# Layer-0 attention output accumulator: one PSUM bank per batch for both query tiles, plus small clean-ups in a fused two-layer cross-attention and MoE kernel

A Trainium2 kernel in Tile, reviewed for correctness before it was run.

## The reference

~~~python
import numpy as np
import jax
import jax.numpy as jnp
def _softmax(x, axis=-1):
    return jax.nn.softmax(x, axis=axis)
def _gelu(x):
    return jax.nn.gelu(x, approximate=True)
def _silu(x):
    return jax.nn.silu(x)
def _sigmoid(x):
    return jax.nn.sigmoid(x)
def _layernorm(x, axis=-1, eps=1e-05):
    m = jnp.mean(x, axis=axis, keepdims=True)
    v = jnp.var(x, axis=axis, keepdims=True)
    return (x - m) / jnp.sqrt(v + eps)
def _scatter_add(tgt, idx, src, axis=0):
    return tgt.at[idx].add(src)
def _segment_sum(src, seg, n):
    return jax.ops.segment_sum(src, seg, n)
kernel_name = 'mk_xattn_ffn_d2_seqx_r8_7acc7f'
def setup_inputs(seed: int=0):
    np.random.seed(seed)
    _w = jnp.asarray
    def _rec_inputs():
        import jax
        import jax.numpy as jnp
        _rk = jax.random.key(seed)
        x = -0.0002928 + 1 * jax.random.normal(jax.random.fold_in(_rk, 1), (8, 256, 128), jnp.float32)
        _lenS = 256 - jax.random.randint(jax.random.fold_in(_rk, 7), (8,), 0, max(1, 256 // 4) + 1, jnp.int32)
        _lenS2 = 256 - jax.random.randint(jax.random.fold_in(_rk, 8), (8,), 0, max(1, 256 // 4) + 1, jnp.int32)
        _ctx_1024P = jax.random.normal(jax.random.fold_in(_rk, 11), (8, 16, 128), jnp.float32)
        _ctx_1024c = jax.random.dirichlet(jax.random.fold_in(_rk, 511), 0.3 * jnp.ones((16,), jnp.float32), (8, 256))
        _ctx_1024t = jnp.einsum('bsk,bkd->bsd', _ctx_1024c, _ctx_1024P)
        _ctx_1024t = _ctx_1024t * jax.lax.rsqrt(jnp.mean(jnp.square(_ctx_1024t)) + 1e-12) * 0.953939
        ctx_1024 = -1.39393e-06 + 0.999914 * (_ctx_1024t + 0.3 * jax.random.normal(jax.random.fold_in(_rk, 611), (8, 256, 128), jnp.float32))
        _validS = jnp.arange(256)[None, :] < _lenS[:, None]
        _validS2 = jnp.arange(256)[None, :] < _lenS2[:, None]
        _causal = jnp.tril(jnp.ones((256, 256), dtype=bool))
        mask_Bx16xS2_ik1 = jnp.where(jnp.broadcast_to(_validS2[:, None, :], (8, 16, 256)), 1, 0).astype(jnp.int32)
        return (x, ctx_1024, mask_Bx16xS2_ik1)
    x, ctx_1024, mask_Bx16xS2_ik1 = _rec_inputs()
    def _L0_xattn_setup():
        import jax, jax.numpy as jnp
        import numpy as np
        D_MODEL = 128
        NUM_HEADS = 16
        D_K = D_MODEL // NUM_HEADS
        NEG = -1000000000.0
        def _split_heads(x, B, L):
            return x.reshape(B, L, NUM_HEADS, D_K).transpose(0, 2, 1, 3)
        key = jax.random.key(seed)
        ks = jax.random.split(key, 12)
        B, L = (2, 256)
        s = 1.0 / np.sqrt(D_MODEL)
        inp = {'query': jax.random.normal(ks[0], (B, L, D_MODEL), jnp.float32), 'key': jax.random.normal(ks[1], (B, L, D_MODEL), jnp.float32), 'value': jax.random.normal(ks[2], (B, L, D_MODEL), jnp.float32), 'hash_q': jax.random.randint(ks[3], (B, NUM_HEADS, L), 0, 2, jnp.int32), 'hash_k': jax.random.randint(ks[4], (B, NUM_HEADS, L), 0, 2, jnp.int32), 'Wq': jax.random.normal(ks[5], (D_MODEL, D_MODEL), jnp.float32) * s, 'bq': jnp.zeros((D_MODEL,), jnp.float32), 'Wk': jax.random.normal(ks[6], (D_MODEL, D_MODEL), jnp.float32) * s, 'bk': jnp.zeros((D_MODEL,), jnp.float32), 'Wv': jax.random.normal(ks[7], (D_MODEL, D_MODEL), jnp.float32) * s, 'bv': jnp.zeros((D_MODEL,), jnp.float32)}
        return inp
    _L0_xattn_all = _L0_xattn_setup()
    _L0_xattn_in = {k: v for k, v in _L0_xattn_all.items() if k in ('Wq', 'bq', 'Wk', 'bk', 'Wv', 'bv')}
    del _L0_xattn_all
    def _L0_ffn_setup():
        import jax, jax.numpy as jnp
        import numpy as np
        N_EMBD = 128
        NUM_EXPERTS = 8
        TOP_K = 2
        D_FF = 4 * N_EMBD
        B, S = (4, 256)
        key = jax.random.key(seed)
        ks = jax.random.split(key, 7)
        scale = lambda fan_in: 1.0 / np.sqrt(fan_in)
        x = jax.random.normal(ks[0], (B, S, N_EMBD), dtype=jnp.float32)
        W_router = jax.random.normal(ks[1], (N_EMBD, NUM_EXPERTS), dtype=jnp.float32) * scale(N_EMBD)
        b_router = jnp.zeros((NUM_EXPERTS,), dtype=jnp.float32)
        W1 = jax.random.normal(ks[2], (NUM_EXPERTS, N_EMBD, D_FF), dtype=jnp.float32) * scale(N_EMBD)
        b1 = jnp.zeros((NUM_EXPERTS, D_FF), dtype=jnp.float32)
        W2 = jax.random.normal(ks[3], (NUM_EXPERTS, D_FF, N_EMBD), dtype=jnp.float32) * scale(D_FF)
        b2 = jnpp = jnp.zeros((NUM_EXPERTS, N_EMBD), dtype=jnp.float32)
        return {'x': x, 'W_router': W_router, 'b_router': b_router, 'W1': W1, 'b1': b1, 'W2': W2, 'b2': b2}
    _L0_ffn_all = _L0_ffn_setup()
    _L0_ffn_in = {k: v for k, v in _L0_ffn_all.items() if k in ('W_router', 'b_router', 'W1', 'b1', 'W2', 'b2')}
    del _L0_ffn_all
    def _L1_xattn_setup():
        import math
        import jax, jax.numpy as jnp
        import numpy as np
        H = 16
        D_MODEL = 128
        D_K = 64
        D_V = 64
        key = jax.random.key(seed)
        ks = jax.random.split(key, 7)
        b, n = (2, 256)
        scale = 1.0 / math.sqrt(D_MODEL)
        return {'q': jax.random.normal(ks[0], (b, n, D_MODEL), jnp.float32), 'k': jax.random.normal(ks[1], (b, n, D_MODEL), jnp.float32), 'v': jax.random.normal(ks[2], (b, n, D_MODEL), jnp.float32), 'w_q': jax.random.normal(ks[3], (H * D_K, D_MODEL), jnp.float32) * scale, 'w_k': jax.random.normal(ks[4], (H * D_K, D_MODEL), jnp.float32) * scale, 'w_v': jax.random.normal(ks[5], (H * D_V, D_MODEL), jnp.float32) * scale, 'w_o': jax.random.normal(ks[6], (D_MODEL, H * D_V), jnp.float32) * scale}
    _L1_xattn_all = _L1_xattn_setup()
    _L1_xattn_in = {k: v for k, v in _L1_xattn_all.items() if k in ('w_q', 'w_k', 'w_v', 'w_o')}
    del _L1_xattn_all
    def _L1_ffn_setup():
        import jax, jax.numpy as jnp
        import numpy as np
        DIM = 128
        HID = 352
        E = 8
        TOPK = 2
        key = jax.random.key(seed)
        ks = jax.random.split(key, 5)
        x = jax.random.normal(ks[0], (4, 256, DIM), dtype=jnp.float32)
        W_gate = jax.random.normal(ks[1], (DIM, E), dtype=jnp.float32) * 0.02
        Wg = jax.random.normal(ks[2], (E, DIM, HID), dtype=jnp.float32) * 0.02
        Wu = jax.random.normal(ks[3], (E, DIM, HID), dtype=jnp.float32) * 0.02
        Wd = jax.random.normal(ks[4], (E, HID, DIM), dtype=jnp.float32) * 0.02
        return {'x': x, 'W_gate': W_gate, 'Wg': Wg, 'Wu': Wu, 'Wd': Wd}
    _L1_ffn_all = _L1_ffn_setup()
    _L1_ffn_in = {k: v for k, v in _L1_ffn_all.items() if k in ('W_gate', 'Wg', 'Wu', 'Wd')}
    del _L1_ffn_all
    return {'x': x, 'ctx_1024': ctx_1024, 'mask_Bx16xS2_ik1': mask_Bx16xS2_ik1, 'L0_xattn_Wq': _L0_xattn_in['Wq'], 'L0_xattn_bq': _L0_xattn_in['bq'], 'L0_xattn_Wk': _L0_xattn_in['Wk'], 'L0_xattn_bk': _L0_xattn_in['bk'], 'L0_xattn_Wv': _L0_xattn_in['Wv'], 'L0_xattn_bv': _L0_xattn_in['bv'], 'L0_ffn_W_router': _L0_ffn_in['W_router'], 'L0_ffn_b_router': _L0_ffn_in['b_router'], 'L0_ffn_W1': _L0_ffn_in['W1'], 'L0_ffn_b1': _L0_ffn_in['b1'], 'L0_ffn_W2': _L0_ffn_in['W2'], 'L0_ffn_b2': _L0_ffn_in['b2'], 'L1_xattn_w_q': _L1_xattn_in['w_q'], 'L1_xattn_w_k': _L1_xattn_in['w_k'], 'L1_xattn_w_v': _L1_xattn_in['w_v'], 'L1_xattn_w_o': _L1_xattn_in['w_o'], 'L1_ffn_W_gate': _L1_ffn_in['W_gate'], 'L1_ffn_Wg': _L1_ffn_in['Wg'], 'L1_ffn_Wu': _L1_ffn_in['Wu'], 'L1_ffn_Wd': _L1_ffn_in['Wd']}
def reference(x, ctx_1024, mask_Bx16xS2_ik1, L0_xattn_Wq, L0_xattn_bq, L0_xattn_Wk, L0_xattn_bk, L0_xattn_Wv, L0_xattn_bv, L0_ffn_W_router, L0_ffn_b_router, L0_ffn_W1, L0_ffn_b1, L0_ffn_W2, L0_ffn_b2, L1_xattn_w_q, L1_xattn_w_k, L1_xattn_w_v, L1_xattn_w_o, L1_ffn_W_gate, L1_ffn_Wg, L1_ffn_Wu, L1_ffn_Wd):
    import jax
    import jax.numpy as jnp
    def _L0_xattn_ref(query, key, value, hash_q, hash_k, Wq, bq, Wk, bk, Wv, bv):
        import jax, jax.numpy as jnp
        import numpy as np
        D_MODEL = 128
        NUM_HEADS = 16
        D_K = D_MODEL // NUM_HEADS
        NEG = -1000000000.0
        def _split_heads(x, B, L):
            return x.reshape(B, L, NUM_HEADS, D_K).transpose(0, 2, 1, 3)
        B, Lq, _ = query.shape
        Lk = key.shape[1]
        q = _split_heads(query @ Wq.T + bq, B, Lq)
        k = _split_heads(key @ Wk.T + bk, B, Lk)
        v = _split_heads(value @ Wv.T + bv, B, Lk)
        scores = jnp.einsum('bhqd,bhkd->bhqk', q, k) / jnp.sqrt(jnp.float32(D_K))
        mask = (hash_q[:, :, :, None] != hash_k[:, :, None, :]).astype(scores.dtype) * NEG
        attn = jax.nn.softmax(scores + mask, axis=-1)
        out = jnp.einsum('bhqk,bhkd->bhqd', attn, v)
        return out.transpose(0, 2, 1, 3).reshape(B, Lq, D_MODEL)
    def _L0_ffn_ref(x, W_router, b_router, W1, b1, W2, b2):
        import jax, jax.numpy as jnp
        import numpy as np
        N_EMBD = 128
        NUM_EXPERTS = 8
        TOP_K = 2
        D_FF = 4 * N_EMBD
        B, S = (4, 256)
        Bv, Sv, D = x.shape
        flat_x = x.reshape(-1, D)
        T = flat_x.shape[0]
        logits = flat_x @ W_router + b_router
        top_vals, top_idx = jax.lax.top_k(logits, TOP_K)
        neg_inf = jnp.full_like(logits, -jnp.inf)
        sparse_logits = neg_inf.at[jnp.arange(T)[:, None], top_idx].set(top_vals)
        router_weights = jax.nn.softmax(sparse_logits, axis=-1)
        final_output = jnp.zeros_like(flat_x)
        for e in range(NUM_EXPERTS):
            expert_mask = jnp.any(top_idx == e, axis=-1)
            h = jax.nn.relu(flat_x @ W1[e] + b1[e])
            y = h @ W2[e] + b2[e]
            w = router_weights[:, e] * expert_mask.astype(x.dtype)
            final_output = final_output + y * w[:, None]
        return final_output.reshape(Bv, Sv, D)
    def _L1_xattn_ref(q, k, v, w_q, w_k, w_v, w_o):
        import math
        import jax, jax.numpy as jnp
        import numpy as np
        H = 16
        D_MODEL = 128
        D_K = 64
        D_V = 64
        b, n, _ = q.shape
        qh = (q @ w_q.T).reshape(b, n, H, D_K).transpose(0, 2, 1, 3)
        kh = (k @ w_k.T).reshape(b, n, H, D_K).transpose(0, 2, 1, 3)
        vh = (v @ w_v.T).reshape(b, n, H, D_V).transpose(0, 2, 1, 3)
        scores = jnp.einsum('bhid,bhjd->bhij', qh, kh) / math.sqrt(D_K)
        causal = jnp.tril(jnp.ones((n, n), dtype=bool))
        scores = jnp.where(causal[None, None], scores, -jnp.inf)
        attn = jax.nn.softmax(scores, axis=-1)
        out = jnp.einsum('bhij,bhjd->bhid', attn, vh)
        out = out.transpose(0, 2, 1, 3).reshape(b, n, H * D_V)
        return out @ w_o.T
    def _L1_ffn_ref(x, W_gate, Wg, Wu, Wd):
        import jax, jax.numpy as jnp
        import numpy as np
        DIM = 128
        HID = 352
        E = 8
        TOPK = 2
        B, T, D = x.shape
        xf = x.reshape(-1, D)
        N = xf.shape[0]
        logits = xf @ W_gate
        w, idx = jax.lax.top_k(logits, TOPK)
        w = jax.nn.softmax(w, axis=-1)
        cw = jnp.zeros((N, E), dtype=x.dtype).at[jnp.arange(N)[:, None], idx].add(w)
        out = jnp.zeros_like(xf)
        for e in range(E):
            h = jax.nn.silu(xf @ Wg[e]) * (xf @ Wu[e])
            out = out + h @ Wd[e] * cw[:, e:e + 1]
        return out.reshape(B, T, D)
    x = x + _L0_xattn_ref(_layernorm(x, axis=-1), ctx_1024, ctx_1024, mask_Bx16xS2_ik1, mask_Bx16xS2_ik1, L0_xattn_Wq, L0_xattn_bq, L0_xattn_Wk, L0_xattn_bk, L0_xattn_Wv, L0_xattn_bv)
    x = x + _L0_ffn_ref(_layernorm(x, axis=-1), L0_ffn_W_router, L0_ffn_b_router, L0_ffn_W1, L0_ffn_b1, L0_ffn_W2, L0_ffn_b2)
    x = x + _L1_xattn_ref(_layernorm(x, axis=-1), ctx_1024, ctx_1024, L1_xattn_w_q, L1_xattn_w_k, L1_xattn_w_v, L1_xattn_w_o)
    x = x + _L1_ffn_ref(_layernorm(x, axis=-1), L1_ffn_W_gate, L1_ffn_Wg, L1_ffn_Wu, L1_ffn_Wd)
    return x
_drawn_inputs = setup_inputs
def setup_inputs(seed=0):
    import zlib
    import numpy as np
    out = dict(_drawn_inputs(seed))
    spreads = {'L0_xattn_bq': (0.0, 0.1),
     'L0_xattn_bk': (0.0, 0.8),
     'L0_xattn_bv': (0.0, 0.1),
     'L0_ffn_b_router': (0.0, 0.1),
     'L0_ffn_b1': (0.0, 0.269),
     'L0_ffn_b2': (0.0, 0.1)}
    factors = {'L1_ffn_W_gate': 8.0, 'L1_ffn_Wg': 8.0, 'L1_ffn_Wu': 8.0, 'L1_ffn_Wd': 8.0}
    for name, (base, spread) in spreads.items():
        noise = np.random.default_rng([zlib.crc32(name.encode()), seed]).standard_normal(out[name].shape)
        drawn = base * np.exp(spread * noise) if base else spread * noise
        out[name] = jnp.asarray(drawn.astype(out[name].dtype))
    for name, factor in factors.items():
        out[name] = (out[name] * factor).astype(out[name].dtype)
    return out
~~~

## The kernel before

This version deadlocked:

~~~text
DeadlockException: Deadlock detected!
Tile v0_2_1237 (needed by I-1238, InstMemset from kernel.py::214) is waiting for a slot of tag 'v0' of pool 'kv' (bufs=2); all of that tag's slots are held by v0_0_243, v0_1_720.
Tile o0_0_1_398 (needed by I-399, InstMatmult from kernel.py::267) is waiting for a slot of tag 'pv' of pool 'ps' (bufs=1); all of that tag's slots are held by o0_0_0_289.
Tile pT0_1_0_3_464 (needed by I-465, InstTensorCopy from kernel.py::162) is waiting for a slot of tag 'pT' of pool 'wk' (bufs=3); all of that tag's slots are held by pT0_1_0_0_380, pT0_1_0_1_408, pT0_1_0_2_435.
Tile pt0_0_1_1_513 (needed by I-514, InstMatmult from kernel.py::254) is waiting for a slot of tag 'pt' of pool 'ps' (bufs=2); all of that tag's slots are held by pt0_0_1_0_486, pt0_1_0_3_459.
Tile pr0_1_1_0_577 (needed by I-583, InstActivation from kernel.py::190) is waiting for a slot of tag 'pr' of pool 'wk' (bufs=3); all of that tag's slots are held by pr0_0_1_1_496, pr0_0_1_2_523, pr0_0_1_3_550.
Tile ns0_1_1_2_0_639 (needed by I-641, InstCustomDveAnt from kernel.py::185) is waiting for a slot of tag 'ns' of pool 'wk' (bufs=4); all of that tag's slots are held by ns0_1_1_0_0_580, ns0_1_1_0_1_586, ns0_1_1_1_0_612, ns0_1_1_1_1_618.
Tile mk0_1_1_3_1_670 (needed by I-671, InstTensorScalarPtr from kernel.py::243) is waiting for a slot of tag 'mk' of pool 'wk' (bufs=3); all of that tag's slots are held by mk0_1_1_2_0_637, mk0_1_1_2_1_643, mk0_1_1_3_0_664.
[cut]
~~~

~~~python
import math
from contextlib import ExitStack
import concourse.bass as bass
import concourse.tile as tile
from concourse import mybir
from concourse.bass import ts
from concourse.masks import make_identity
from concourse._compat import with_exitstack
F32 = mybir.dt.float32
I32 = mybir.dt.int32
AF = mybir.ActivationFunctionType
ALU = mybir.AluOpType
AX = mybir.AxisListType
P = 128
B = 8
S = 256
QT = S // P
D = 128
H = 16
DK0 = 8
DK1 = 64
E = 8
FF0 = 512
FF1 = 352
G = 512
GT = G // P
NG = B * S // G
NEG = -1.0e9
HUGE = 1.0e30
EPS = 1e-5
CH0 = [(c * P, P) for c in range(FF0 // P)]
CH1 = [(c, min(P, FF1 - c)) for c in range(0, FF1, P)]
@with_exitstack
def kernel_body(
    ctx: ExitStack,
    tc: tile.TileContext,
    x: bass.AP,
    ctxT: bass.AP,
    hash_k: bass.AP,
    hash_q: bass.AP,
    wq0: bass.AP,
    wk0: bass.AP,
    bq0: bass.AP,
    bk0: bass.AP,
    wv0: bass.AP,
    bv0: bass.AP,
    wr0: bass.AP,
    br0: bass.AP,
    w1: bass.AP,
    b1: bass.AP,
    w2: bass.AP,
    b2: bass.AP,
    wq1: bass.AP,
    wk1: bass.AP,
    wv1: bass.AP,
    wo1: bass.AP,
    wr1: bass.AP,
    wg: bass.AP,
    wu: bass.AP,
    wd: bass.AP,
    out: bass.AP,
):
    nc = tc.nc
    cst = ctx.enter_context(tc.tile_pool(name="cst", bufs=1))
    wp = ctx.enter_context(tc.tile_pool(name="wp", bufs=1))
    xp = ctx.enter_context(tc.tile_pool(name="xp", bufs=1))
    kv = ctx.enter_context(tc.tile_pool(name="kv", bufs=2))
    wk = ctx.enter_context(tc.tile_pool(name="wk", bufs=2))
    sm = ctx.enter_context(tc.tile_pool(name="sm", bufs=3))
    ps = ctx.enter_context(tc.tile_pool(name="ps", bufs=2, space=bass.MemoryType.PSUM))
    def bank(tag, name, bufs=2):
        return ps.tile([P, 512], F32, tag=tag, name=name, bufs=bufs)
    def load(shape, src, name, dt=F32, pool=None, tag=None):
        t = (pool or cst).tile(shape, dt, tag=tag or name, name=name)
        nc.sync.dma_start(out=t, in_=src)
        return t
    xt = [xp.tile([P, D], F32, tag=f"x{i}", name=f"x{i}") for i in range(B * QT)]
    ct = [xp.tile([P, S], F32, tag=f"c{b}", name=f"c{b}") for b in range(B)]
    def load_tokens(b):
        for i in range(b * QT, (b + 1) * QT):
            nc.sync.dma_start(out=xt[i], in_=x[ts(i, P), :])
        nc.sync.dma_start(out=ct[b], in_=ctxT[:, ts(b, S)])
    hks = {}
    def load_hash(b, half):
        if b < B:
            t = wk.tile([P, H // 2, S], I32, tag="hk", name=f"hk{b}_{half}")
            row = hash_k[b : b + 1, ts(half, H // 2 * S)]
            nc.sync.dma_start(
                out=t.rearrange("p h s -> p (h s)"), in_=row.partition_broadcast(P)
                if False else row.to_broadcast([P, H // 2 * S]),
            )
            hks[b, half] = t
    load_tokens(0)
    wq0_sb = load([P, 4, P], wq0, "wq0")
    wk0_sb = load([P, 4, P], wk0, "wk0")
    bq0_sb = load([P, 4], bq0, "bq0")
    bk0_sb = load([P, 4], bk0, "bk0")
    wv0_sb = load([P, D], wv0, "wv0")
    bv0_sb = load([P, D], bv0.to_broadcast([P, D]), "bv0")
    hq_sb = load([P, B * QT * H], hash_q, "hq", dt=I32)
    load_hash(0, 0)
    load_hash(0, 1)
    load_tokens(1)
    wr0_sb = load([P, E], wr0, "wr0")
    br0_sb = load([P, E], br0.to_broadcast([P, E]), "br0")
    b1_sb = load([P, E * len(CH0)], b1, "b1")
    b2_sb = load([E, D], b2, "b2")
    w1_sb = wp.tile([P, E, FF0], F32, tag="wa", name="w1")
    w2_sb = wp.tile([P, E, len(CH0), D], F32, tag="wb", name="w2")
    for e in range(E):
        nc.sync.dma_start(out=w1_sb[:, e, :], in_=w1[e])
        nc.sync.dma_start(out=w2_sb[:, e], in_=w2[e].rearrange("(c p) d -> p c d", p=P))
    for b in range(2, B):
        load_tokens(b)
    wq1_sb = load([P, H * DK1], wq1, "wq1")
    wk1_sb = load([P, H * DK1], wk1, "wk1")
    wv1_sb = load([P, H * DK1], wv1, "wv1")
    wo1_sb = load([P, H * DK1 // P, D], wo1.rearrange("(c p) d -> p c d", p=P), "wo1")
    wr1_sb = load([P, E], wr1, "wr1")
    ident = cst.tile([P, P], F32, tag="ident", name="ident")
    make_identity(nc, ident)
    sel = cst.tile([E, E, P], F32, tag="sel", name="sel")
    nc.vector.tensor_copy(sel, ident[:E, :E].unsqueeze(2).to_broadcast([E, E, P]))
    tri = cst.tile([P, S], F32, tag="tri", name="tri")
    nc.gpsimd.memset(tri, 0.0)
    nc.gpsimd.affine_select(
        out=tri[:, P:], in_=tri[:, P:], pattern=[[-1, P]], compare_op=ALU.is_ge,
        fill=-HUGE, base=0, channel_multiplier=1,
    )
    mhalf = cst.tile([P, GT], F32, tag="mhalf", name="mhalf")
    nc.gpsimd.memset(mhalf, -0.5)
    rev = cst.tile([P, GT, E], F32, tag="rev", name="rev")
    for e in range(E):
        nc.gpsimd.memset(rev[:, :, e : e + 1], float(E - e))
    def norm_T(tiles, name):
        n = len(tiles)
        mv = sm.tile([P, GT, 2], F32, tag="mv", name=f"mv{name}")
        for i, t in enumerate(tiles):
            st = sm.tile([P, 6], F32, tag="st", name=f"st{name}_{i}")
            nc.vector.bn_stats(out=st, in_=t)
            nc.vector.bn_aggr(out=mv[:, i, :], in_=st)
        ve = sm.tile([P, GT], F32, tag="ve", name=f"ve{name}")
        nc.vector.tensor_scalar(ve[:, :n], mv[:, :n, 1], EPS, None, ALU.add)
        rs = sm.tile([P, GT], F32, tag="rs", name=f"rs{name}")
        nc.gpsimd.tensor_tensor(rs[:, :n], ve[:, :n], mhalf[:, :n], ALU.pow)
        pt = bank("pt", f"np{name}")
        for i, t in enumerate(tiles):
            xn = sm.tile([P, D], F32, tag="xn", name=f"xn{name}_{i}")
            nc.vector.tensor_scalar(
                xn, t, mv[:, i, 0:1], rs[:, i : i + 1], ALU.subtract, ALU.mult
            )
            nc.tensor.transpose(pt[:, ts(i, P)], xn, ident)
        xnT = wk.tile([P, n * P], F32, tag=f"xnT{n}", name=f"xnT{name}")
        nc.scalar.copy(xnT, pt[:, : n * P])
        return xnT
    evacs = [0]
    def evac(dst, src):
        evacs[0] += 1
        if evacs[0] % 2:
            nc.scalar.copy(dst, src)
        else:
            nc.vector.tensor_copy(dst, src)
    def pipeline(items):
        live = []
        for it in items:
            if callable(it):
                it()
                continue
            live.append(list(it))
            for st in list(live):
                st.pop(0)()
                if not st:
                    live.remove(st)
            yield
        while live:
            for st in list(live):
                st.pop(0)()
                if not st:
                    live.remove(st)
            yield
    def softmax_row(sc, add, pr, rowsum, name):
        n = sc.shape[-1]
        ns = wk.tile([P, S], F32, tag="ns", name=f"ns{name}", bufs=4)
        nm = sm.tile([P, 1], F32, tag="nm", name=f"nm{name}", bufs=6)
        nc.vector.tensor_tensor_reduce(
            out=ns[:, :n], in0=sc, in1=add, scale=-1.0, scalar=3.0e38,
            op0=ALU.add, op1=ALU.min, accum_out=nm,
        )
        if rowsum is None:
            nc.scalar.activation(pr, ns[:, :n], AF.Exp, bias=nm, scale=-1.0)
        else:
            nc.scalar.activation(pr, ns[:, :n], AF.Exp, bias=nm, scale=-1.0, accum_out=rowsum)
    def attn0(b):
        c = {}
        def prep():
            xnT = norm_T(xt[b * QT : (b + 1) * QT], f"a{b}")
            qT = kv.tile([P, 4, S], F32, tag="q0", name=f"q0_{b}")
            kT = kv.tile([P, 4, S], F32, tag="k0", name=f"k0_{b}")
            for g in range(0, 4, 2):
                pq = bank("pt", f"pq0_{b}_{g}")
                pk = bank("sc", f"pk0_{b}_{g}")
                for i in range(2):
                    nc.tensor.matmul(pq[:, ts(i, S)], lhsT=wq0_sb[:, g + i, :], rhs=xnT, start=True, stop=True)
                    nc.tensor.matmul(pk[:, ts(i, S)], lhsT=wk0_sb[:, g + i, :], rhs=ct[b], start=True, stop=True)
                for i in range(2):
                    nc.vector.tensor_scalar(
                        qT[:, g + i, :], pq[:, ts(i, S)], bq0_sb[:, g + i : g + i + 1],
                        1.0 / math.sqrt(DK0), ALU.add, ALU.mult,
                    )
                    nc.scalar.activation(
                        kT[:, g + i, :], pk[:, ts(i, S)], AF.Identity, bias=bk0_sb[:, g + i : g + i + 1]
                    )
            v = kv.tile([P, QT, H, DK0 + 1], F32, tag="v0", name=f"v0_{b}")
            nc.gpsimd.memset(v, 1.0)
            pv = bank("pt", f"pvp0_{b}")
            for t in range(QT):
                nc.tensor.matmul(pv[:, ts(t, D)], lhsT=ct[b][:, ts(t, P)], rhs=wv0_sb, start=True, stop=True)
            for t in range(QT):
                nc.vector.tensor_tensor(
                    v[:, t, :, :DK0],
                    pv[:, ts(t, D)].rearrange("p (h d) -> p h d", d=DK0),
                    bv0_sb.rearrange("p (h d) -> p h d", d=DK0),
                    ALU.add,
                )
            c.update(qT=qT, kT=kT, v=v)
        def unit(qt, half, j):
            u = f"{b}_{qt}_{half}_{j}"
            heads = [(2 * half + i, 4 * (2 * half + i) + j) for i in range(2)]
            rows = slice(32 * j, 32 * j + DK0)
            def scores():
                if j == 0 and half == 0:
                    c["o", qt] = None
                sc = bank("sc", f"sc{u}").rearrange("p (h s) -> p h s", s=S)
                for i, (g, h) in enumerate(heads):
                    nc.tensor.matmul(
                        sc[:, i, :], lhsT=c["qT"][rows, g, ts(qt, P)], rhs=c["kT"][rows, g, :],
                        start=True, stop=True,
                    )
                pr = wk.tile([P, 2, S], F32, tag="pr", name=f"pr{u}", bufs=3)
                for i, (g, h) in enumerate(heads):
                    mk = wk.tile([P, S], F32, tag="mk", name=f"mk{u}_{i}", bufs=3)
                    k = (b * QT + qt) * H + h
                    nc.vector.tensor_scalar(
                        mk, hks[b, half][:, h - half * H // 2, :], hq_sb[:, k : k + 1],
                        NEG, ALU.not_equal, ALU.mult,
                    )
                    softmax_row(sc[:, i, :], mk, pr[:, i, :], None, f"{u}_{i}")
                c[u] = pr
            def flip():
                pr = c[u]
                pt = bank("pt", f"pt{u}")
                for i in range(2):
                    for t in range(QT):
                        nc.tensor.transpose(pt[:, ts(QT * i + t, P)], pr[:, i, ts(t, P)], ident)
                pT = wk.tile([P, 2 * QT, P], F32, tag="pT", name=f"pT{u}", bufs=3)
                evac(pT.rearrange("p a q -> p (a q)"), pt)
                c[u] = pT
            def values():
                pT = c.pop(u)
                if c.get(("o", qt)) is None:
                    c["o", qt] = bank("pv", f"o0_{b}_{qt}", bufs=1)[:, : H * (DK0 + 1)].rearrange(
                        "p (h d) -> p h d", d=DK0 + 1
                    )
                o = c["o", qt]
                for i, (g, h) in enumerate(heads):
                    for t in range(QT):
                        nc.tensor.matmul(
                            o[:, h, :], lhsT=pT[:, QT * i + t, :], rhs=c["v"][:, t, h, :],
                            start=(t == 0), stop=(t == QT - 1),
                        )
                if half == 1 and j == 3:
                    rd = sm.tile([P, H], F32, tag="rd", name=f"rd{u}")
                    nc.vector.reciprocal(rd, o[:, :, DK0])
                    on = sm.tile([P, H, DK0], F32, tag="on", name=f"on{u}")
                    nc.vector.tensor_tensor(
                        on, o[:, :, :DK0], rd.unsqueeze(2).to_broadcast([P, H, DK0]), ALU.mult
                    )
                    xi = xt[b * QT + qt]
                    nc.vector.tensor_tensor(xi, xi, on.rearrange("p h d -> p (h d)"), ALU.add)
            return scores, flip, values
        yield prep
        for half in range(2):
            for qt in range(QT):
                for j in range(4):
                    yield unit(qt, half, j)
            yield lambda half=half: load_hash(b + 1, half)
    def attn1(b):
        c = {}
        NC = H * DK1 // P // 2
        def norm():
            c["xnT"] = norm_T(xt[b * QT : (b + 1) * QT], f"b{b}")
        def prep(hf):
            qT = kv.tile([P, NC, S], F32, tag="q1", name=f"q1_{b}_{hf}")
            kT = kv.tile([P, NC, S], F32, tag="k1", name=f"k1_{b}_{hf}")
            v = kv.tile([P, QT, NC * P], F32, tag="v1", name=f"v1_{b}_{hf}")
            for w in range(0, NC, 2):
                pq = bank("pt", f"pq1_{b}_{hf}_{w}")
                pk = bank("sc", f"pk1_{b}_{hf}_{w}")
                for i in range(2):
                    cols = ts(hf * NC + w + i, P)
                    nc.tensor.matmul(pq[:, ts(i, S)], lhsT=wq1_sb[:, cols], rhs=c["xnT"], start=True, stop=True)
                    nc.tensor.matmul(pk[:, ts(i, S)], lhsT=wk1_sb[:, cols], rhs=ct[b], start=True, stop=True)
                nc.vector.tensor_scalar(
                    qT[:, w : w + 2, :].rearrange("p c s -> p (c s)"), pq,
                    1.0 / math.sqrt(DK1), None, ALU.mult,
                )
                nc.scalar.copy(kT[:, w : w + 2, :].rearrange("p c s -> p (c s)"), pk)
            for t in range(QT):
                pv = bank("pt", f"pvp1_{b}_{hf}_{t}")
                nc.tensor.matmul(
                    pv, lhsT=ct[b][:, ts(t, P)], rhs=wv1_sb[:, ts(hf, NC * P)], start=True, stop=True
                )
                evac(v[:, t, :], pv)
            c["kq", hf] = (qT, kT, v)
        def unit(hf, qt, r, w, n):
            u = f"{b}_{hf}_{qt}_{r}_{w}"
            rows = slice(DK1 * r, DK1 * (r + 1))
            nk = qt + 1
            first, last = (r, w) == (0, 0), r == 1 and w + n == NC
            def scores():
                qT, kT, v = c["kq", hf]
                if first:
                    c["sum", hf, qt] = sm.tile([P, 2 * NC], F32, tag="sum", name=f"sum{u}")
                sc = bank("sc", f"sd{u}").rearrange("p (h s) -> p h s", h=n)
                for i in range(n):
                    nc.tensor.matmul(
                        sc[:, i, :], lhsT=qT[rows, w + i, ts(qt, P)], rhs=kT[rows, w + i, : nk * P],
                        start=True, stop=True,
                    )
                pr = wk.tile([P, n, nk * P], F32, tag="pr", name=f"ps{u}", bufs=3)
                for i in range(n):
                    h = 2 * (w + i) + r
                    softmax_row(
                        sc[:, i, :], tri[:, (QT - nk) * P :], pr[:, i, :],
                        c["sum", hf, qt][:, h : h + 1], f"d{u}_{i}",
                    )
                c[u] = pr
            def flip():
                pr = c[u]
                pt = bank("pt", f"pd{u}")
                for i in range(n):
                    for t in range(nk):
                        nc.tensor.transpose(pt[:, ts(nk * i + t, P)], pr[:, i, ts(t, P)], ident)
                pT = wk.tile([P, n * nk, P], F32, tag="pT", name=f"pU{u}", bufs=3)
                evac(pT.rearrange("p a q -> p (a q)"), pt)
                c[u] = pT
            def values():
                pT = c.pop(u)
                v = c["kq", hf][2]
                if first:
                    c["o", hf, qt] = bank("pv", f"o1_{u}", bufs=1)
                o = c["o", hf, qt]
                for i in range(n):
                    h = 2 * (w + i) + r
                    for t in range(nk):
                        nc.tensor.matmul(
                            o[:, ts(h, DK1)], lhsT=pT[:, nk * i + t, :], rhs=v[:, t, ts(h, DK1)],
                            start=(t == 0), stop=(t == nk - 1),
                        )
                if last:
                    project(hf, qt)
            return scores, flip, values
        def project(hf, qt):
            u = f"{b}_{hf}_{qt}"
            nh = 2 * NC
            rd = sm.tile([P, nh], F32, tag="rd", name=f"re{u}")
            nc.vector.reciprocal(rd, c["sum", hf, qt])
            on = wk.tile([P, nh, DK1], F32, tag="on1", name=f"om{u}", bufs=1)
            nc.vector.tensor_tensor(
                on, c["o", hf, qt].rearrange("p (h d) -> p h d", d=DK1),
                rd.unsqueeze(2).to_broadcast([P, nh, DK1]), ALU.mult,
            )
            pt = bank("pt", f"pot{u}")
            flat = on.rearrange("p h d -> p (h d)")
            for k in range(NC):
                nc.tensor.transpose(pt[:, ts(k, P)], flat[:, ts(k, P)], ident)
            oT = wk.tile([P, NC, P], F32, tag="oT", name=f"oT{u}", bufs=1)
            nc.scalar.copy(oT.rearrange("p c q -> p (c q)"), pt)
            y = bank("pv", f"yo{u}", bufs=1)[:, :D]
            for k in range(NC):
                nc.tensor.matmul(
                    y, lhsT=oT[:, k, :], rhs=wo1_sb[:, hf * NC + k, :], start=(k == 0), stop=(k == NC - 1)
                )
            xi = xt[b * QT + qt]
            nc.vector.tensor_tensor(xi, y, xi, ALU.add)
        yield norm
        for hf in range(2):
            yield lambda hf=hf: prep(hf)
            for r in range(2):
                yield unit(hf, 0, r, 0, 4)
            for r in range(2):
                for w in range(0, NC, 2):
                    yield unit(hf, 1, r, w, 2)
    def route(xnT, wr, br, name):
        pl = bank("pt", f"pl{name}")
        for i in range(GT):
            nc.tensor.matmul(pl[:, ts(i, E)], lhsT=xnT[:, ts(i, P)], rhs=wr, start=True, stop=True)
        def s8(tag):
            return sm.tile([P, GT, E], F32, tag=tag, name=f"{tag}{name}", bufs=1)
        def s1(tag):
            return sm.tile([P, GT], F32, tag=tag, name=f"{tag}{name}", bufs=1)
        def over(t):
            return t.unsqueeze(2).to_broadcast([P, GT, E])
        lg = s8("lg")
        logits = pl[:, : GT * E].rearrange("p (t e) -> p t e", e=E)
        if br is None:
            nc.vector.tensor_copy(lg, logits)
        else:
            nc.vector.tensor_tensor(lg, logits, br.unsqueeze(1).to_broadcast([P, GT, E]), ALU.add)
        def first_max(src, k):
            m, cand, c, oh = s1(f"m{k}"), s8(f"ca{k}"), s1(f"c{k}"), s8(f"oh{k}")
            nc.vector.tensor_reduce(m, src, AX.X, ALU.max)
            nc.vector.tensor_tensor(cand, src, over(m), ALU.is_equal)
            nc.vector.tensor_tensor(cand, cand, rev, ALU.mult)
            nc.vector.tensor_reduce(c, cand, AX.X, ALU.max)
            nc.vector.tensor_tensor(oh, rev, over(c), ALU.is_equal)
            return m, oh
        m1, oh1 = first_max(lg, 1)
        rest = s8("rest")
        nc.vector.scalar_tensor_tensor(rest, oh1, -HUGE, lg, ALU.mult, ALU.add)
        m2, oh2 = first_max(rest, 2)
        d, ex, den, p1, p2 = s1("d"), s1("ex"), s1("den"), s1("p1"), s1("p2")
        nc.vector.tensor_tensor(d, m2, m1, ALU.subtract)
        nc.scalar.activation(ex, d, AF.Exp)
        nc.vector.tensor_scalar(den, ex, 1.0, None, ALU.add)
        nc.vector.reciprocal(p1, den)
        nc.vector.tensor_tensor(p2, ex, p1, ALU.mult)
        nc.vector.tensor_tensor(oh1, oh1, over(p1), ALU.mult)
        nc.vector.tensor_tensor(oh2, oh2, over(p2), ALU.mult)
        nc.vector.tensor_tensor(oh1, oh1, oh2, ALU.add)
        pw = bank("pt", f"pw{name}")
        for i in range(GT):
            nc.tensor.transpose(pw[:E, ts(i, P)], oh1[:, i, :], ident)
        wT = sm.tile([E, G], F32, tag="wT", name=f"wT{name}", bufs=2)
        nc.vector.tensor_copy(wT, pw[:E, :])
        return wT
    def spread(wT, e, name):
        pb = bank("h", f"pb{name}_{e}")
        nc.tensor.matmul(pb, lhsT=sel[:, e, :], rhs=wT, start=True, stop=True)
        wb = wk.tile([P, G], F32, tag="wb", name=f"wb{name}_{e}")
        nc.scalar.copy(wb, pb)
        return wb
    def add_back(g, yp, name, store):
        yT = wk.tile([P, G], F32, tag="yT", name=f"yT{name}", bufs=1)
        nc.vector.tensor_copy(yT, yp)
        pt = bank("pt", f"py{name}")
        for i in range(GT):
            nc.tensor.transpose(pt[:, ts(i, P)], yT[:, ts(i, P)], ident)
        for i in range(GT):
            k = g * GT + i
            nc.vector.tensor_tensor(xt[k], pt[:, ts(i, P)], xt[k], ALU.add)
            if store:
                nc.sync.dma_start(out=out[ts(k, P), :], in_=xt[k])
    def ffn0(g):
        name = f"f{g}"
        xnT = norm_T(xt[g * GT : (g + 1) * GT], name)
        wT = route(xnT, wr0_sb, br0_sb, name)
        yp = bank("y", f"yp{name}", bufs=1)
        nc.tensor.matmul(yp, lhsT=b2_sb, rhs=wT, start=True, stop=False)
        yield
        late = None
        for e in range(E):
            wb = spread(wT, e, name)
            for c, (o, n) in enumerate(CH0):
                ph = bank("h", f"ph{name}_{e}_{c}")
                nc.tensor.matmul(ph, lhsT=w1_sb[:, e, o : o + n], rhs=xnT, start=True, stop=True)
                if late:
                    late(False)
                h = wk.tile([P, G], F32, tag="h", name=f"h{name}_{e}_{c}")
                k = e * len(CH0) + c
                nc.scalar.activation(h, ph, AF.Relu, bias=b1_sb[:, k : k + 1])
                hw = wk.tile([P, G], F32, tag="hw", name=f"hw{name}_{e}_{c}")
                nc.vector.tensor_tensor(hw, h, wb, ALU.mult)
                def late(end, e=e, c=c, hw=hw):
                    nc.tensor.matmul(yp, lhsT=w2_sb[:, e, c, :], rhs=hw, start=False, stop=end)
                yield
        late(True)
        add_back(g, yp, name, False)
        yield
    def ffn1(g, weights):
        wg_sb, wu_sb, wd_sb = weights
        name = f"g{g}"
        xnT, wT = c1[g]
        yp = bank("y", f"yp{name}", bufs=1)
        late = None
        for e in range(E):
            wb = spread(wT, e, name)
            for c, (o, n) in enumerate(CH1):
                pg = bank("sc", f"pg{name}_{e}_{c}")
                pu = bank("pt", f"pu{name}_{e}_{c}")
                nc.tensor.matmul(pg[:n], lhsT=wg_sb[:, e, o : o + n], rhs=xnT, start=True, stop=True)
                nc.tensor.matmul(pu[:n], lhsT=wu_sb[:, e, o : o + n], rhs=xnT, start=True, stop=True)
                if late:
                    late(False)
                s = wk.tile([P, G], F32, tag="h", name=f"s{name}_{e}_{c}")
                nc.scalar.activation(s[:n], pg[:n], AF.Silu)
                t = wk.tile([P, G], F32, tag="t", name=f"t{name}_{e}_{c}")
                nc.vector.tensor_tensor(t[:n], s[:n], pu[:n], ALU.mult)
                hw = wk.tile([P, G], F32, tag="hw", name=f"hw{name}_{e}_{c}")
                nc.vector.tensor_tensor(hw[:n], t[:n], wb[:n], ALU.mult)
                def late(end, e=e, c=c, n=n, hw=hw):
                    nc.tensor.matmul(
                        yp, lhsT=wd_sb[:n, e, c, :], rhs=hw[:n], start=(e == 0 and c == 0), stop=end
                    )
        late(True)
        add_back(g, yp, name, True)
    def together(a, na, f, nf):
        ia = jf = 0
        a, f = iter(a), iter(f)
        more = [True, True]
        while any(more):
            k = 0 if more[0] and (not more[1] or ia * nf <= jf * na) else 1
            if next((a, f)[k], more) is more:
                more[k] = False
            elif k:
                jf += 1
            else:
                ia += 1
    per = S * GT // G
    nb = G // S
    def both(l0, l1):
        items = []
        for g in l0:
            for b in range(g * nb, (g + 1) * nb):
                items.append((16, attn0(b)))
        for g in l1:
            for b in range(g * nb, (g + 1) * nb):
                items.append((12, attn1(b)))
        return (it for _, gen in items for it in gen), sum(n for n, _ in items) + 2
    for step in range(NG + 2):
        items, n = both([step] if step < NG else [], [step - 2] if step >= 2 else [])
        f = ffn0(step - 1) if 1 <= step <= NG else ()
        together(pipeline(items), n, f, E * len(CH0) + 2)
    wg_sb = wp.tile([P, E, FF1], F32, tag="wa", name="wg")
    wu_sb = wp.tile([P, E, FF1], F32, tag="wb", name="wu")
    wd_sb = wp.tile([P, E, len(CH1), D], F32, tag="wd", name="wd")
    for e in range(E):
        nc.sync.dma_start(out=wg_sb[:, e, :], in_=wg[e])
        nc.sync.dma_start(out=wu_sb[:, e, :], in_=wu[e])
        for c, (o, n) in enumerate(CH1):
            nc.sync.dma_start(out=wd_sb[:n, e, c, :], in_=wd[e, o : o + n, :])
    c1 = {}
    def ready(g):
        xnT = norm_T(xt[g * GT : (g + 1) * GT], f"g{g}")
        c1[g] = (xnT, route(xnT, wr1_sb, None, f"g{g}"))
    for g in range(NG):
        ready(g)
        ffn1(g, (wg_sb, wu_sb, wd_sb))
def _layout(inputs):
    import numpy as np
    a = {k: np.asarray(v) for k, v in inputs.items()}
    def heads0(w):
        t = np.zeros((D, 4, 4, 32), w.dtype)
        t[..., :DK0] = w.T.reshape(D, 4, 4, DK0)
        return t.reshape(D, 4, P)
    def bias0(v):
        t = np.zeros((4, 32, 4), v.dtype)
        t[:, :DK0, :] = v.reshape(4, 4, DK0).transpose(1, 2, 0)
        return t.reshape(P, 4)
    mask = a["mask_Bx16xS2_ik1"]
    laid = {
        "x": a["x"].reshape(B * S, D),
        "ctxT": a["ctx_1024"].reshape(B * S, D).T,
        "hash_k": mask.reshape(B, H * S),
        "hash_q": mask.reshape(B, H, QT, P).transpose(3, 0, 2, 1).reshape(P, B * QT * H),
        "wq0": heads0(a["L0_xattn_Wq"]),
        "wk0": heads0(a["L0_xattn_Wk"]),
        "bq0": bias0(a["L0_xattn_bq"]),
        "bk0": bias0(a["L0_xattn_bk"]),
        "wv0": a["L0_xattn_Wv"].T,
        "bv0": a["L0_xattn_bv"].reshape(1, D),
        "wr0": a["L0_ffn_W_router"],
        "br0": a["L0_ffn_b_router"].reshape(1, E),
        "w1": a["L0_ffn_W1"],
        "b1": a["L0_ffn_b1"].reshape(E, FF0 // P, P).transpose(2, 0, 1).reshape(P, -1),
        "w2": a["L0_ffn_W2"],
        "b2": a["L0_ffn_b2"],
        "wq1": a["L1_xattn_w_q"].T,
        "wk1": a["L1_xattn_w_k"].T,
        "wv1": a["L1_xattn_w_v"].T,
        "wo1": a["L1_xattn_w_o"].T,
        "wr1": a["L1_ffn_W_gate"],
        "wg": a["L1_ffn_Wg"],
        "wu": a["L1_ffn_Wu"],
        "wd": a["L1_ffn_Wd"],
    }
    return {k: np.ascontiguousarray(v) for k, v in laid.items()}
def kernel(**inputs):
    import concourse.bacc as _bacc
    from concourse.bass_utils import run_bass_kernel_spmd as _run
    nc = _bacc.Bacc("TRN2", target_bir_lowering=False, num_devices=1)
    arrays, args = {}, []
    for name, v in _layout(inputs).items():
        arrays[f"in_{name}"] = v
        args.append(nc.dram_tensor(f"in_{name}", v.shape, mybir.dt.from_np(v.dtype), kind="ExternalInput").ap())
    args.append(nc.dram_tensor("out_0", (B * S, D), F32, kind="ExternalOutput").ap())
    with tile.TileContext(nc) as tc:
        kernel_body(tc, *args)
    r = _run(nc, [arrays], core_ids=[0])
    return r.results[0]["out_0"].reshape(B, S, D)
~~~

## The change

The kernel runs two layers of cross-attention and top-2 MoE, with attention units in a three-stage software pipeline (scores, flip, values) interleaved with the first FFN. Layer-0 attention visits head halves in the outer loop and query tiles in the inner loop, so both query tiles' outputs are open at the same time. The change keeps both in a single PSUM bank per batch, laid out as query tile, head, value-plus-rowsum, so that the one-slot `pv` tag is enough. It also drops a dead conditional in the hash load, a reset that is no longer needed, and an unused variable.

~~~diff
--- before.py
+++ after.py
@@ -85,10 +85,9 @@
         if b < B:
             t = wk.tile([P, H // 2, S], I32, tag="hk", name=f"hk{b}_{half}")
             row = hash_k[b : b + 1, ts(half, H // 2 * S)]
             nc.sync.dma_start(
-                out=t.rearrange("p h s -> p (h s)"), in_=row.partition_broadcast(P)
-                if False else row.to_broadcast([P, H // 2 * S]),
+                out=t.rearrange("p h s -> p (h s)"), in_=row.to_broadcast([P, H // 2 * S])
             )
             hks[b, half] = t
     load_tokens(0)
     wq0_sb = load([P, 4, P], wq0, "wq0")
@@ -227,10 +226,8 @@
             u = f"{b}_{qt}_{half}_{j}"
             heads = [(2 * half + i, 4 * (2 * half + i) + j) for i in range(2)]
             rows = slice(32 * j, 32 * j + DK0)
             def scores():
-                if j == 0 and half == 0:
-                    c["o", qt] = None
                 sc = bank("sc", f"sc{u}").rearrange("p (h s) -> p h s", s=S)
                 for i, (g, h) in enumerate(heads):
                     nc.tensor.matmul(
                         sc[:, i, :], lhsT=c["qT"][rows, g, ts(qt, P)], rhs=c["kT"][rows, g, :],
@@ -256,13 +253,13 @@
                 evac(pT.rearrange("p a q -> p (a q)"), pt)
                 c[u] = pT
             def values():
                 pT = c.pop(u)
-                if c.get(("o", qt)) is None:
-                    c["o", qt] = bank("pv", f"o0_{b}_{qt}", bufs=1)[:, : H * (DK0 + 1)].rearrange(
-                        "p (h d) -> p h d", d=DK0 + 1
-                    )
-                o = c["o", qt]
+                if "o" not in c:
+                    c["o"] = bank("pv", f"o0_{b}", bufs=1)[:, : QT * H * (DK0 + 1)].rearrange(
+                        "p (t h d) -> p t h d", t=QT, d=DK0 + 1
+                    )
+                o = c["o"][:, qt]
                 for i, (g, h) in enumerate(heads):
                     for t in range(QT):
                         nc.tensor.matmul(
                             o[:, h, :], lhsT=pT[:, QT * i + t, :], rhs=c["v"][:, t, h, :],
@@ -515,9 +512,8 @@
             elif k:
                 jf += 1
             else:
                 ia += 1
-    per = S * GT // G
     nb = G // S
     def both(l0, l1):
         items = []
         for g in l0:
~~~

## The check

The check is the build for the chip, then a run in the instruction-level simulator with its race detector on. The run must end, and the outputs must be finite and agree with the reference within bounds. The ways it can end:

A. it passes
B. a data race: two accesses to the same memory (SBUF, PSUM or DRAM) that nothing orders, a PSUM bank conflict among them
C. a semaphore race: a wait that different increments can meet, or an increment or clear that is not ordered with a wait and can change what the wait sees
D. deadlock or hang: instructions wait on each other for ever, whether the build finds the cycle, the simulator stops, or the run times out
E. NaN or inf turns up in an output or on the way
F. wrong values: finite, but they differ from the reference by more than the check allows
G. a read of memory that was never written or still holds another tile's data, or an access out of bounds
H. the build refuses the kernel: no space, an operand or instruction that the hardware rules do not allow, or a check of the builder such as low-precision accumulation
I. the chip stops the program with an error

## The review, before the run

**Old failure.** `o0_0_0` was still needed by half 1 when `o0_0_1` asked for the only `pv` slot. The other reported waiters (`pT`, `pt`, `pr`, `ns`, `mk`, `v0`) follow from that. Now `if "o" not in c` makes one tile per `attn0(b)`, and `c` is fresh per batch.

**Slots, in program order.** If every tag is satisfiable in code order, no slot cycle exists, so each tag is walked.
- `pv` (1): each pipeline trip runs values(k-2), flip(k-1), scores(k). The last values of batch b therefore precede the first of b+1, and within one step all `attn0` values precede `attn1` values. In `project`, `on` reads `o1` before `y` takes the slot, and `y` is consumed at once.
- `pt`, `sc`, `h` (2 each): every tile is filled and drained inside one straight-line call, and none lives across a `yield`.
- `y` (1): one `yp` per FFN group, closed by `add_back`.
- `pr`, `pT` (3): at most two live.
- `v0`, `q0`, `k0` and `q1`, `k1`, `v1` (2): the next prep overlaps only the last two units of the previous set.
- `hk` (2): `load_hash(b + 1, half)` is traced after the last scores of that half.
- `sum` (3): the qt0 tile is released at values of the second unit, well before the fourth `sum` tile.
- `wa`, `wb` in `wp`: `wg` and `wu` are written after all of `ffn0`.

**Space.** PSUM is 2+2+1+2+1 = 8 banks. SBUF sums to about 203 KiB per partition with 32-byte padding, against about 208 KiB usable. That is tight, but it fits and is unchanged.

**New bank layout.** QT·H·9 = 288 columns, 1152 bytes, fits one 2 KiB bank. `o = c["o"][:, qt]` gives [P, 16, 9], and `o[:, h, :]` matches the `v` slice of nine columns. The key "o" collides with nothing in `c`. No use of the old `("o", qt)` key remains in `attn0`, and `per` was unused.

**Accumulation bits.** Each head's group is two adjacent matmuls, `start=(t == 0)`, `stop=(t == QT - 1)`. A later start clears the bank's bits but not its data, as the Trainium skill, "PSUM — Partial Sum Buffer", states. No group is open when another starts, so finished columns of either query tile survive.

**Least trusted place.** VectorE reads qt 0 (`rd`, `on`) at half 1, j 3, and the next trip's PE matmuls write qt 1 columns of the same bank. Column-only ordering would be a bank collision. Both accesses are to one tile, however, and the framework serialises same-bank pairs within a tensor, so the matmul waits for the read.

**Completeness of reads.** At `half == 1 and j == 3` all 16 heads of that qt are written: heads 0–7 in half 0, 8–15 in half 1. The ones column gives the row sum. `wd_sb[:n]`, `hw[:n]` and `pg[:n]` are partial, and all are read with the same n = 96. `wq0` and `wk0` are zero-padded to 128 columns.

**Layout.** The `heads0` and `bias0` positions 32j+d match `rows`. `hash_q` index `(b * QT + qt) * H + h` matches its transpose. The `tri` slices give the right causal block for qt 0 and qt 1.

**Ordering of `xt`.** At step s, attn0, ffn0 and attn1 touch groups s, s-1 and s-2, and each pipeline drains before the next step.

**Numerics.** The mask is identical for queries and keys, so every row has a matching key. Exp arguments are at most 0. Routing breaks ties by lowest index. Expert flips from fp32 noise are possible but unlikely.

**Residual risk.** Nothing after scheduling has run yet: the int32 pointer scalar in `mk`, the gpsimd `pow` and the custom reduction are unproven in the simulator.

Chances: A 0.78, B 0.03, C 0.01, D 0.05, E 0.01, F 0.06, G 0.02, H 0.03, I 0.01.

Forecast: A

## The result

The version passed the check.

## Why

**The slot cycle is gone.** The earlier run shows the cycle, and this pass shows that it is gone. Code order in `attn0` is half 0 (qt 0, then qt 1), then half 1 (qt 0, then qt 1).

In the earlier version the holder, `o0_0_0`, is first written in half 0 at qt 0. The waiter, `o0_0_1`, is first written in half 0 at qt 1. The holder's last reads, `rd` and `on`, come in half 1 at qt 0, after the waiter.

The tool text closes the loop. All `pT` slots are held by `pT0_1_0_0`, `pT0_1_0_1` and `pT0_1_0_2`, which are half 0, qt 1 units whose values must write `o0_0_1`. Half 1's `pT` tiles come later in that tag, so the matmuls that would finish `o0_0_0` could not start.

Now `if "o" not in c:` makes one `pv` tile per batch, first written by the batch's first values call and last read at half 1, qt 1, j 3. `pipeline` steps the oldest unit first, so that read precedes the next batch's first values call. In code order, each `pv` tile is finished before the next one is first written.

**Columns.** `[:, : QT * H * (DK0 + 1)]` is 288 of 512 fp32 columns, inside one bank. `o = c["o"][:, qt]` keeps the query tiles apart. Without `[:, qt]` in a view of one tile, qt 1's heads 0–7 would overwrite qt 0's before half 1 read them, giving finite wrong values (not run).

**Accumulation bits.** All 32 head groups of a batch share the bank, and each is two adjacent matmuls: `start=(t == 0), stop=(t == QT - 1)`. The Trainium skill, "PSUM — Partial Sum Buffer", says a starting matmul clears the bank's written bits in its quadrants but not its data. A closed group therefore keeps its result. With the loops swapped, t outside heads, the next head's start would clear an open group's bits, and the second matmul would overwrite instead of add (not run).

**Read beside write.** At half 1, j 3, VectorE reads qt 0's columns, and the next unit's matmuls write qt 1's columns of the same bank. Both are accesses to one tile, and the framework orders same-bank pairs within a tensor. The run with the race detector on passed, which agrees with this.

**Space.** The tags `pt` 2, `sc` 2, `pv` 1, `h` 2 and `y` 1 fill all eight banks. Curing the deadlock with a second `pv` bank would have asked for nine (not run). SBUF counts to about 203 KiB per partition.

**Other edits.** The hash load keeps the branch that `if False` already selected. The removed reset set a key that nothing reads any more, and `per` was unused.

**What stays open.** The margin of agreement with the reference is not shown. The reported deadlock list is cut, and no run isolates the accumulator change from the small clean-ups, although reading shows the latter to be inert.

## On a chip

No chip run is shown. The same skill page on PSUM reports that two engines in one bank and quadrant at once give an error on the chip, so the shared bank rests there on the framework's semaphores. By "ScalarE: Activation LUTs" of the Trainium skill, table-based Exp is not fp32-exact, and the attention's Exp feeds both routers, so a close top-2 routing choice could fall differently; whether any does is shown by nothing.

## The review in hindsight

The forecast was right. The deciding step was the `pv` walk: one tile per `attn0(b)`, with "The last values of batch b therefore precede the first of b+1", read off the trip order of `pipeline`. The check that no accumulation group is open when another starts settled the value risk of the shared bank.

Two steps were thinner than their wording. "The other reported waiters (`pT`, `pt`, `pr`, `ns`, `mk`, `v0`) follow from that" is asserted; the link through the three held `pT` tiles, which makes it a cycle, is not written out.

"If every tag is satisfiable in code order, no slot cycle exists, so each tag is walked" claims too much, since `ns`, `mk`, `nm`, `hw`, `wb`, `wT` and the `xnT` tags are not walked. They hold: `ns`, `nm` and `mk` are consumed within the scores call, and `hw` needs one live tile in code order because `late` reads the previous one before the next is written. `wb` serves one expert at a time, and at most two `wT` and `xnT` tiles are needed.

The residual doubts about the int32 pointer scalar, the gpsimd `pow` and the custom reduction were fair, since the earlier build stopped in a deadlock; the pass answers them for the simulator only.

## What to carry to other kernels

When a loop visits output tiles more than once, compare each accumulator's last read with the next tile's first write in code order. If they overlap, and the work that finishes the first tile waits behind work that needs the second, as through the held `pT` slots here, a one-slot tag cannot serve them, as the earlier deadlock here shows. Before merging accumulators into one bank, check that the columns are disjoint, that the total fits 2 KiB per partition, that every accumulation group closes before another start in that bank, and that something orders each engine's read of one accumulator against the matmuls that write another in the same bank. Count the banks of all tags before choosing between more slots and a merged tile.
